# A change to a kernel

A Trainium2 kernel in Tile. Each change is traced through the code before it is run; then its result is given, and at the end why.

## The inputs

From the reference program:

~~~python
kernel_name = 'mk_adj_resnorm_d2_adj_64_6da680'
def setup_inputs(seed: int = 0):
    np.random.seed(seed)
    _w = jnp.asarray
    def _rec_inputs():
        import jax
        import jax.numpy as jnp
        _gk = jax.random.key(seed)
        x = -9.806e-05 + 1 * jax.random.normal(jax.random.fold_in(_gk, 1), (4096, 64), jnp.float32)
        _a = jax.random.bernoulli(jax.random.fold_in(_gk, 2), 0.00390625, (4096, 4096))
        _af = _a.astype(jnp.float32)
        adj = _af
        return x, adj
    x, adj = _rec_inputs()
    def _L0_gnn_setup():
        import jax, jax.numpy as jnp
        import numpy as np
        N, D_IN, D_OUT = (8192, 64, 64)
        MAX_NEIGH = 100
        DECAY = 0.5
        key = jax.random.key(seed)
        k1, k2, k3, k4 = jax.random.split(key, 4)
        stdv = 1.0 / np.sqrt(D_OUT)
        inputs = {'input': jax.random.normal(k1, (N, D_IN), dtype=jnp.float32), 'adj': jax.random.randint(k2, (N, N), 0, 2).astype(jnp.float32), 'weight': jax.random.uniform(k3, (D_IN, D_OUT), minval=-stdv, maxval=stdv, dtype=jnp.float32), 'bias': jax.random.uniform(k4, (D_OUT,), minval=-stdv, maxval=stdv, dtype=jnp.float32)}
        return inputs
    _L0_gnn_all = _L0_gnn_setup()
    _L0_gnn_in = {k: v for k, v in _L0_gnn_all.items() if k in ('weight', 'bias', )}
    del _L0_gnn_all
    def _L1_gnn_setup():
        import jax, jax.numpy as jnp
        import numpy as np
        N, D_IN, D_OUT = (16384, 64, 64)
        AVG_DEG = 32.0
        L2_EPS = 1e-12
        key = jax.random.key(seed)
        kx, ka, kw, kb = jax.random.split(key, 4)
        X = jax.random.normal(kx, (N, D_IN), dtype=jnp.float32)
        adj = (jax.random.uniform(ka, (N, N)) < AVG_DEG / N).astype(jnp.float32)
        bound = 1.0 / np.sqrt(2 * D_IN)
        W = jax.random.uniform(kw, (2 * D_IN, D_OUT), dtype=jnp.float32, minval=-bound, maxval=bound)
        b = jax.random.uniform(kb, (D_OUT,), dtype=jnp.float32, minval=-bound, maxval=bound)
        return {'X': X, 'adj': adj, 'W': W, 'b': b}
    _L1_gnn_all = _L1_gnn_setup()
    _L1_gnn_in = {k: v for k, v in _L1_gnn_all.items() if k in ('W', 'b', )}
    del _L1_gnn_all
    return {
        "x": x,
        "adj": adj,
        "L0_gnn_weight": _L0_gnn_in["weight"],
        "L0_gnn_bias": _L0_gnn_in["bias"],
        "L1_gnn_W": _L1_gnn_in["W"],
        "L1_gnn_b": _L1_gnn_in["b"],
    }
~~~

## The kernel

This version passes the check below.

~~~python
from contextlib import ExitStack
import concourse.bass as bass
import concourse.tile as tile
from concourse import mybir
from concourse.bass import ts
from concourse.masks import make_identity
from concourse._compat import with_exitstack
F32 = mybir.dt.float32
BF16 = mybir.dt.bfloat16
FP16 = mybir.dt.float16
F8 = mybir.dt.float8e4
I16 = mybir.dt.int16
AF = mybir.ActivationFunctionType
ALU = mybir.AluOpType
AX = mybir.AxisListType
PE = mybir.EngineType.PE
ACT = mybir.EngineType.Activation
DVE = mybir.EngineType.DVE
P = 128
R = 512
TB = R // P
KB = 4
MAX_NEIGH = 100
STEP = 128.0
W_EXP = 127 - MAX_NEIGH
LO = 2048.0
LN_EPS = 1e-5
L2_EPS = 1e-12
@with_exitstack
def adj_resnorm_kernel(
    ctx: ExitStack,
    tc: tile.TileContext,
    x: bass.AP,
    adjT: bass.AP,
    w0: bass.AP,
    b0: bass.AP,
    w1: bass.AP,
    b1: bass.AP,
    out: bass.AP,
):
    nc = tc.nc
    D = w0.shape[0]
    NG, NK = adjT.shape[0], adjT.shape[1]
    NB = NK * KB
    PSUM = bass.MemoryType.PSUM
    const = ctx.enter_context(tc.tile_pool(name="const", bufs=1))
    a8p = ctx.enter_context(tc.tile_pool(name="a8", bufs=52))
    wp = ctx.enter_context(tc.tile_pool(name="wp", bufs=2))
    epi = ctx.enter_context(tc.tile_pool(name="epi", bufs=2))
    one = ctx.enter_context(tc.tile_pool(name="one", bufs=2))
    small = ctx.enter_context(tc.tile_pool(name="small", bufs=2))
    ps_v = ctx.enter_context(tc.tile_pool(name="ps_v", bufs=2, space=PSUM))
    ps_a = ctx.enter_context(tc.tile_pool(name="ps_a", bufs=1, space=PSUM))
    ps_m = ctx.enter_context(tc.tile_pool(name="ps_m", bufs=2, space=PSUM))
    chunks = []
    for g in range(NG):
        n = 1 if g == 0 else 2 if g < 4 else 4
        chunks += [[(g, k) for k in range(k0, k0 - n, -1)] for k0 in range(NK - 1, -1, -n)]
    steps = [s for c in chunks for s in c]
    A = [[None] * NK for _ in range(NG)]
    def load(g, k):
        a = a8p.tile([P, KB, R], F8, tag="a8", name=f"a8_{g}_{k}")
        n = 2 if (g, k) == steps[0] else 1
        for h in range(n):
            qs = slice(h * KB // n, (h + 1) * KB // n)
            nc.gpsimd.dma_start(out=a[:, qs, :], in_=adjT[g, k][:, qs, :])
        A[g][k] = a
    loads = iter(steps)
    def load_next(n):
        for _ in range(n):
            s = next(loads, None)
            if s is not None:
                load(*s)
    load_next(1)
    pick = const.tile([P, 2 * NB - 1], BF16, name="pick")
    nc.gpsimd.memset(pick, 0.0)
    nc.gpsimd.memset(pick[:, NB - 1 : NB], 1.0)
    rep = const.tile([P, KB, NB], BF16, name="rep")
    nc.gpsimd.memset(rep, 0.0)
    tri = const.tile([P, P], BF16, name="tri")
    nc.gpsimd.memset(tri, 0.0)
    right = const.tile([P, NB], BF16, name="right")
    nc.gpsimd.memset(right, 0.0)
    def select(t, op, fill, pattern, base=0, slope=-1):
        nc.gpsimd.affine_select(
            out=t, in_=t, compare_op=op, fill=fill, base=base, pattern=pattern, channel_multiplier=slope
        )
    for q in range(KB):
        select(rep, ALU.not_equal, 1.0, [[0, KB], [-1, NB]], base=-q * NB, slope=1)
    select(tri, ALU.is_ge, -STEP, [[1, P]])
    select(tri, ALU.not_equal, STEP * MAX_NEIGH, [[1, P]])
    for q in range(KB):
        select(right[q * NB : (q + 1) * NB], ALU.is_ge, -STEP, [[1, NB]])
    ones = const.tile([P, 1], BF16, name="ones")
    nc.vector.memset(ones, 1.0)
    zero = const.tile([P, 1], F32, name="zero")
    nc.vector.memset(zero, 0.0)
    eps_ln = const.tile([P, 1], F32, name="eps_ln")
    nc.vector.memset(eps_ln, LN_EPS)
    ident = const.tile([P, P], F32, name="ident")
    make_identity(nc, ident)
    w0_sb = const.tile([P, D], F32, name="w0_sb")
    wn_sb = const.tile([P, D], F32, name="wn_sb")
    w1_sb = const.tile([D + 1, 2 * D], F32, name="w1_sb")
    b0_sb = const.tile([P, D], F32, name="b0_sb")
    x1 = const.tile([P, NB, D], F32, name="x1")
    xhl = const.tile([P, NB, 2 * D], FP16, name="xhl")
    def load_weights():
        nc.sync.dma_start(out=w0_sb[0:D, :], in_=w0)
        nc.sync.dma_start(out=w0_sb[D:P, :], in_=w0)
        for bs in x_half:
            nc.sync.dma_start(out=x1[:, bs, :], in_=x[:, bs, :])
        nc.sync.dma_start(out=wn_sb[0:D, :], in_=w1[D : 2 * D, :])
        nc.sync.dma_start(out=wn_sb[D:P, :], in_=w1[D : 2 * D, :])
        nc.sync.dma_start(out=w1_sb[0:D, 0:D], in_=w1[0:D, :])
        nc.sync.dma_start(out=w1_sb[0:D, D : 2 * D], in_=w1[D : 2 * D, :])
        nc.sync.dma_start(out=w1_sb[D : D + 1, 0:D], in_=b1[None, :])
        nc.sync.dma_start(out=b0_sb, in_=b0.partition_broadcast(P))
    x_half = [slice(NB // 2, NB), slice(0, NB // 2)]
    def split_x(bs):
        xr = epi.tile([P, NB // 2, D], F32, tag="xr", bufs=1, name=f"xr_{bs.start}")
        nc.scalar.copy(xhl[:, bs, 0:D], x1[:, bs, :])
        nc.vector.tensor_tensor(xr, x1[:, bs, :], xhl[:, bs, 0:D], ALU.subtract)
        nc.scalar.mul(xhl[:, bs, D : 2 * D], xr, LO)
    def prepare():
        nc.vector.tensor_scalar(w0_sb[0:D, :], w0_sb[0:D, :], 2.0**W_EXP, None, ALU.mult)
        nc.vector.tensor_scalar(w0_sb[D:P, :], w0_sb[D:P, :], 2.0**W_EXP / LO, None, ALU.mult)
        nc.vector.tensor_scalar(wn_sb[D:P, :], wn_sb[D:P, :], 1.0 / LO, None, ALU.mult)
        nc.vector.memset(w1_sb[D : D + 1, D : 2 * D], 0.0)
        nc.vector.tensor_tensor(x1, x1, b0_sb.unsqueeze(1).to_broadcast([P, NB, D]), ALU.add)
    x1hl = const.tile([P, NB, 2 * D], FP16, name="x1hl")
    c1 = const.tile([P, NB, D], F32, name="c1")
    part = [const.tile([P, R], F32, name=f"part_{g}") for g in range(1, NG)]
    deg = [const.tile([P, TB], F32, name=f"deg_{g}") for g in range(NG)]
    least = [const.tile([P, TB], F32, name=f"least_{g}") for g in range(NG)]
    x1T = const.tile([D + 1, R], F32, name="x1T")
    nc.vector.memset(x1T[D : D + 1, :], 1.0)
    cnt = {}
    cs = {}
    near = {}
    counted = set()
    def count(g, k, first, last):
        if first:
            cnt[g] = ps_m.tile([P, R], F32, tag="m", name=f"cnt_{g}_{k}")
        for q in range(KB):
            b = k * KB + q
            nc.tensor.matmul(
                cnt[g][q * NB : (q + 1) * NB, :],
                lhsT=pick[:, NB - 1 - b : 2 * NB - 1 - b],
                rhs=A[g][k][:, q, :],
                start=first,
                stop=last,
            )
        counted.add((g, k))
        if last:
            new = one.tile([P, R], BF16, tag="cs", name=f"cs_{g}_{k}")
            if g in cs:
                nc.vector.tensor_tensor(new, cnt[g], cs[g], ALU.add)
            else:
                nc.vector.tensor_copy(new, cnt[g])
            cs[g] = new
    def spread(g, k):
        pr = ps_m.tile([P, R], F32, tag="m", name=f"rep_{g}_{k}")
        nc.tensor.matmul(pr, lhsT=rep, rhs=cs[g], start=True, stop=True)
        near[g] = epi.tile([P, R], BF16, tag="near", name=f"near_{g}_{k}")
        nc.scalar.copy(near[g], pr)
        if k == 0:
            pd = ps_m.tile([P, TB], F32, tag="m", name=f"deg_{g}")
            for t in range(TB):
                nc.tensor.matmul(pd[:, t : t + 1], lhsT=cs[g][:, ts(t, P)], rhs=ones, start=True, stop=True)
            nc.vector.tensor_scalar(deg[g], pd, 1.0, 1.0, ALU.add, ALU.max)
            nc.vector.tensor_scalar(least[g], deg[g], L2_EPS, None, ALU.mult)
            nc.vector.tensor_tensor(least[g], least[g], least[g], ALU.mult)
    def tri_sums(g, k):
        v = [ps_v.tile([P, 2, R], F32, tag="v", name=f"v_{g}_{k}_{h}") for h in range(2)]
        for q in range(KB):
            nc.tensor.matmul(v[q // 2][:, q % 2, :], lhsT=tri, rhs=A[g][k][:, q, :], start=True, stop=False)
        return v
    def weigh(g, k, v, nr):
        w = wp.tile([P, KB, R], I16, tag="w", name=f"w_{g}_{k}")
        for q in range(KB):
            rows = slice(q * NB, (q + 1) * NB)
            b = k * KB + q
            nc.tensor.matmul(
                v[q // 2][:, q % 2, :],
                lhsT=right[rows, b : b + 1].to_broadcast([NB, P]),
                rhs=nr[rows, :],
                start=False,
                stop=True,
            )
        nc.scalar.activation(w[:, 0:2, :], v[0], AF.Relu)
        nc.vector.tensor_scalar(w[:, 2:4, :], v[1], 0.0, None, ALU.max)
        return w
    def gather(acc, g, k, w):
        for q in range(KB):
            b = k * KB + q
            nc.tensor.matmul(
                acc,
                lhsT=xhl[:, b, :],
                rhs=w[:, q, :].bitcast(BF16),
                start=(k, q) == (NK - 1, 0),
                stop=(k, q) == (0, KB - 1),
            )
    def second(acc, g, bs, first, last):
        for b in bs:
            nc.tensor.matmul(
                acc, lhsT=x1hl[:, b, :], rhs=A[g][b // KB][:, b % KB, :], start=b == first, stop=b == last
            )
    def left_plan(g):
        todo = [b for k in range(g - 2, -1, -1) for b in range(k * KB, (k + 1) * KB)]
        late = list(range((g - 1) * KB, g * KB)) if g else []
        return todo, late
    def root(v, eps, name):
        s = small.tile([P, TB], F32, tag="s", name=f"s_{name}")
        nc.scalar.activation(s, v, AF.Sqrt, bias=eps)
        q = small.tile([P, TB], F32, tag="q", name=f"q_{name}")
        nc.vector.tensor_tensor(q, s, s, ALU.mult)
        nc.vector.scalar_tensor_tensor(q, q, eps, v, ALU.add, ALU.add)
        r = small.tile([P, TB], F32, tag="r", name=f"r_{name}")
        nc.vector.reciprocal(q, q)
        nc.vector.scalar_tensor_tensor(r, s, 2.0, q, ALU.mult, ALU.mult)
        return r
    def moments(y, name):
        st = small.tile([P, TB, 6], F32, tag="st", name=f"st_{name}")
        mv = small.tile([P, TB, 2], F32, tag="mv", name=f"mv_{name}")
        for t in range(TB):
            nc.vector.bn_stats(st[:, t, :], y[:, t, :])
        for t in range(TB):
            nc.vector.bn_aggr(mv[:, t, :], st[:, t, :])
        return mv, root(mv[:, :, 1], eps_ln, name)
    acc0, hT0 = {}, {}
    def first_a(g):
        hT = epi.tile([P, R], F32, tag="hT", name=f"hT0_{g}")
        nc.scalar.copy(hT, acc0[g])
        hT0[g] = hT
    def first_b(g):
        hT = hT0[g]
        pz = ps_m.tile([P, TB, D], F32, tag="m", name=f"pz0_{g}")
        for t in range(TB):
            nc.tensor.matmul(pz[:, t, :], lhsT=hT[:, ts(t, P)], rhs=w0_sb, start=True, stop=True)
        xs = x1[:, ts(g, TB), :]
        y = epi.tile([P, TB, D], F32, tag="y", name=f"y0_{g}")
        nc.vector.tensor_tensor(y, pz, xs, ALU.add)
        mv, rstd = moments(y, f"l0_{g}")
        for t in range(TB):
            nc.vector.tensor_scalar(
                xs[:, t, :], y[:, t, :], mv[:, t, 0:1], rstd[:, t : t + 1], ALU.subtract, ALU.mult
            )
        hl = x1hl[:, ts(g, TB), :]
        nc.scalar.copy(hl[:, :, 0:D], xs)
        xl = epi.tile([P, TB, D], F32, tag="z", name=f"xl_{g}")
        nc.vector.tensor_tensor(xl, xs, hl[:, :, 0:D], ALU.subtract)
        nc.scalar.mul(hl[:, :, D : 2 * D], xl, LO)
    def first_c(g):
        px = ps_m.tile([D, R], F32, tag="m", name=f"px_{g}")
        for t in range(TB):
            nc.tensor.transpose(px[:, ts(t, P)], x1[:, g * TB + t, :], ident)
        nc.scalar.copy(x1T[0:D, :], px)
    def first_d(g):
        p = ps_m.tile([P, TB, 2 * D], F32, tag="m", name=f"pu_{g}")
        for t in range(TB):
            nc.tensor.matmul(p[:, t, :], lhsT=x1T[:, ts(t, P)], rhs=w1_sb, start=True, stop=True)
        t1 = epi.tile([P, TB, D], F32, tag="sq", name=f"t1_{g}")
        nc.vector.tensor_tensor(
            t1, p[:, :, 0:D], deg[g].unsqueeze(2).to_broadcast([P, TB, D]), ALU.mult
        )
        nc.vector.tensor_tensor(c1[:, ts(g, TB), :], p[:, :, D : 2 * D], t1, ALU.add)
    def last_a(g, acc):
        hT = epi.tile([P, R], F32, tag="hT", name=f"hT1_{g}")
        if g:
            nc.vector.tensor_tensor(hT, acc, part[g - 1], ALU.add)
        else:
            nc.vector.tensor_copy(hT, acc)
        return hT
    def last_b(g, hT):
        pz = ps_m.tile([P, TB, D], F32, tag="m", name=f"pz1_{g}")
        for t in range(TB):
            nc.tensor.matmul(pz[:, t, :], lhsT=hT[:, ts(t, P)], rhs=wn_sb, start=True, stop=True)
        z = epi.tile([P, TB, D], F32, tag="z", name=f"z_{g}")
        nc.vector.tensor_tensor(z, pz, c1[:, ts(g, TB), :], ALU.add)
        nc.scalar.activation(z, z, AF.Relu)
        sq = epi.tile([P, TB, D], F32, tag="sq", name=f"sq_{g}")
        nc.scalar.activation(sq, z, AF.Square)
        ss = small.tile([P, TB], F32, tag="ss", name=f"ss_{g}")
        nc.vector.tensor_reduce(ss, sq, AX.X, ALU.add)
        nc.vector.tensor_tensor(ss, ss, least[g], ALU.max)
        rn = root(ss, zero, f"n_{g}")
        y = epi.tile([P, TB, D], F32, tag="y", name=f"y1_{g}")
        nc.vector.tensor_tensor(y, z, rn.unsqueeze(2).to_broadcast([P, TB, D]), ALU.mult)
        nc.gpsimd.tensor_tensor(y, y, x1[:, ts(g, TB), :], ALU.add)
        mv, rstd = moments(y, f"l1_{g}")
        off = small.tile([P, TB], F32, tag="off", name=f"off_{g}")
        nc.vector.scalar_tensor_tensor(off, mv[:, :, 0], -1.0, rstd, ALU.mult, ALU.mult)
        o = epi.tile([P, TB, D], F32, tag="o", name=f"o_{g}")
        for t in range(TB):
            nc.scalar.activation(
                o[:, t, :], y[:, t, :], AF.Identity, bias=off[:, t : t + 1], scale=rstd[:, t : t + 1]
            )
        nc.sync.dma_start(out=out[g], in_=o)
    order = ctx.enter_context(ExitStack())
    order.enter_context(tc.manual_schedule(engines={PE, ACT, DVE}))
    if True:
        idle = const.tile([P, R], BF16, name="idle")
        nc.vector.memset(idle, 0.0)
        pi = ps_m.tile([P, R], F32, tag="m", name="pi")
        for i in range(8):
            nc.tensor.matmul(pi, lhsT=idle[:, 0:P], rhs=idle, start=True, stop=True)
        load_next(3)
        load_weights()
        load_next(4)
        count(0, NK - 1, True, True)
        spread(0, NK - 1)
        held = None
        acc1 = plan = None
        for c, chunk in enumerate(chunks):
            ahead = chunks[c + 1] if c + 1 < len(chunks) else []
            n, m = len(chunk), len(ahead)
            shares = [ahead[i * m // n : (i + 1) * m // n] for i in range(n)]
            if chunk[0][0] > 1:
                for i in range(0, n, 2):
                    shares[i : i + 2] = [shares[i] + shares[i + 1], []]
            nr = near[chunk[0][0]]
            for i, (g, k) in enumerate(chunk):
                load_next(1)
                v = tri_sums(g, k)
                mine = shares[i]
                for s in mine:
                    count(*s, s == ahead[0], s == ahead[-1])
                w = weigh(g, k, v, nr)
                if g == 0 and k > NK - 4:
                    [lambda: split_x(x_half[0]), lambda: split_x(x_half[1]), prepare][NK - 1 - k]()
                if held is not None:
                    hg, hk, _ = held
                    if hk == NK - 1:
                        acc0[hg] = ps_a.tile([P, R], F32, tag="acc0", name=f"acc0_{hg}")
                    gather(acc0[hg], *held)
                    if hk == 0:
                        first_a(hg)
                held = (g, k, w)
                if (g, k) == (0, NK - 4):
                    order.close()
                    order.enter_context(tc.manual_schedule(engines={PE}))
                if g and k == NK - 3:
                    acc1 = ps_a.tile([P, R], F32, tag="acc1", name=f"acc_left_{g}")
                    plan = (g, *left_plan(g))
                    left = g * KB
                    turns = NK
                if plan is not None:
                    pg, todo, late = plan
                    quota = -(-left // turns)
                    turns -= 1
                    bs = []
                    while len(bs) < quota:
                        if todo and (pg, todo[0] // KB) in counted:
                            bs.append(todo.pop(0))
                        elif late and not todo and (pg, k) != (g, NK - 3) and not (pg == g and k > 2):
                            bs.append(late.pop(0))
                        else:
                            break
                    for b in bs:
                        second(acc1, pg, [b], b if left == pg * KB else None, b if left == 1 else None)
                        left -= 1
                    if not left:
                        nc.vector.tensor_copy(part[pg - 1], acc1)
                        plan = None
                if mine and mine[-1] == ahead[-1]:
                    spread(*ahead[-1])
                if g:
                    if k == NK - 2:
                        first_b(g - 1)
                    if k == NK - 4:
                        first_c(g - 1)
                    if k == NK - 5:
                        first_d(g - 1)
        gather(acc0[NG - 1], *held)
        first_a(NG - 1)
        pg, todo, late = plan
        for b in todo + late:
            second(acc1, pg, [b], None, b if left == 1 else None)
            left -= 1
        nc.vector.tensor_copy(part[pg - 1], acc1)
        own = (NG - 1) * KB
        acc = {}
        order = [0, 1] + list(range(NG - 1, 1, -1))
        def right_of(g, bs):
            if g not in acc:
                i = order.index(g)
                pool, tag = (ps_v, "v") if i % 4 < 2 else (ps_a, f"acc{i % 2}")
                acc[g] = pool.tile([P, R], F32, tag=tag, name=f"acc_right_{g}")
            second(acc[g], g, bs, g * KB, NB - 1)
        right_of(0, range(0, own))
        first_b(NG - 1)
        right_of(1, range(KB, own))
        waiting = None
        for i, g in enumerate(order):
            right_of(g, range(own if g < 2 else g * KB, NB))
            if g == 1:
                first_c(NG - 1)
            if waiting is not None:
                last_b(*waiting)
            if g == 1:
                first_d(NG - 1)
            waiting = (g, last_a(g, acc[g]))
        last_b(*waiting)
_INS = ["x", "adjT", "L0_gnn_weight", "L0_gnn_bias", "L1_gnn_W", "L1_gnn_b"]
def kernel(**inputs):
    import numpy as np
    import concourse.bacc as bacc
    from concourse.bass_utils import run_bass_kernel_spmd
    n, d = inputs["x"].shape
    arrays = dict(inputs)
    a = np.asarray(arrays.pop("adj")).reshape(n // R, R, n // (KB * P), KB, P)
    arrays["adjT"] = a.transpose(0, 2, 4, 3, 1)
    arrays["x"] = np.asarray(inputs["x"]).reshape(n // P, P, d).transpose(1, 0, 2)
    nc = bacc.Bacc("TRN2", target_bir_lowering=False, num_devices=1)
    sent, args = {}, []
    for name in _INS:
        v = np.ascontiguousarray(arrays[name])
        sent[f"in_{name}_dram"] = v
        args.append(nc.dram_tensor(f"in_{name}_dram", v.shape, mybir.dt.from_np(v.dtype), kind="ExternalInput").ap())
    args.append(nc.dram_tensor("out_0_dram", (n // R, P, TB, d), F32, kind="ExternalOutput").ap())
    with tile.TileContext(nc) as tc:
        adj_resnorm_kernel(tc, *args)
    r = run_bass_kernel_spmd(nc, [sent], core_ids=[0])
    o = r.results[0]["out_0_dram"]
    return np.ascontiguousarray(o.transpose(0, 2, 1, 3)).reshape(n, d)
~~~

## The check

Each version is built for the chip and then run in the instruction-level simulator with its race detector on. The run must end, and the outputs must be finite and agree with the reference within bounds. A version can fail by a data race, a semaphore race, a deadlock, NaN or inf, wrong values, a read of memory that it has not written, or a refusal by the build. The simulator fills memory that was never written with NaN and refuses most reads of bytes that still belong to an earlier tile. Tile gives a tile its slot at its first write; tiles of one tag take their slots in the order in which the code first writes them, while other ready work may be reordered; a deadlock over slots is found when the kernel is built. The race detector takes semaphore waits and drains, with what follows from them, as order. Queue order serves between TensorE's matmuls and transposes, except in the row-tile case below; on another engine it does not order a compute instruction's write after an earlier compute instruction's read, whatever the distance. It also counts as data races, when nothing orders them, two engines on one PSUM bank and 32-partition quadrant, reads included; two matmuls from different row tiles of one tiling mode into one bank and quadrant; and two Pool instructions in which different Q7 cores both read or both write the same 16 partitions, the cores being counted from each operand's start partition. A wait on an engine's compute instruction covers its earlier compute instructions. Most reads of SBUF or PSUM bytes last written under another tensor's name are refused, padding included.

## Change 1, to the kernel above

~~~diff
--- before.py
+++ after.py
@@ -20,6 +20,7 @@
 R = 512
 TB = R // P
 KB = 4
+H = P // 2
 MAX_NEIGH = 100
 STEP = 128.0
 W_EXP = 127 - MAX_NEIGH
@@ -42,9 +43,11 @@
     D = w0.shape[0]
     NG, NK = adjT.shape[0], adjT.shape[1]
     NB = NK * KB
+    NH = 2 * NB
     PSUM = bass.MemoryType.PSUM
     const = ctx.enter_context(tc.tile_pool(name="const", bufs=1))
-    a8p = ctx.enter_context(tc.tile_pool(name="a8", bufs=52))
+    a16p = ctx.enter_context(tc.tile_pool(name="a16", bufs=13))
+    a8p = ctx.enter_context(tc.tile_pool(name="a8", bufs=NK * (NK + 1) // 2 - 1))
     wp = ctx.enter_context(tc.tile_pool(name="wp", bufs=2))
     epi = ctx.enter_context(tc.tile_pool(name="epi", bufs=2))
     one = ctx.enter_context(tc.tile_pool(name="one", bufs=2))
@@ -58,39 +61,60 @@
         chunks += [[(g, k) for k in range(k0, k0 - n, -1)] for k0 in range(NK - 1, -1, -n)]
     steps = [s for c in chunks for s in c]
     A = [[None] * NK for _ in range(NG)]
+    A8 = [[None] * NK for _ in range(NG)]
     def load(g, k):
-        a = a8p.tile([P, KB, R], F8, tag="a8", name=f"a8_{g}_{k}")
+        a = a16p.tile([P, KB, R], BF16, tag="a16", name=f"a16_{g}_{k}")
         n = 2 if (g, k) == steps[0] else 1
         for h in range(n):
             qs = slice(h * KB // n, (h + 1) * KB // n)
             nc.gpsimd.dma_start(out=a[:, qs, :], in_=adjT[g, k][:, qs, :])
         A[g][k] = a
-    loads = iter(steps)
+    def keep(g, k):
+        if g == NG - 1:
+            A8[g][k] = A[g][k]
+        elif k >= g:
+            a = a8p.tile([P, KB, R], F8, tag="a8", name=f"a8_{g}_{k}")
+            nc.gpsimd.dma_start(out=a, in_=A[g][k])
+            A8[g][k] = a
+    n_loaded = [0]
     def load_next(n):
         for _ in range(n):
-            s = next(loads, None)
-            if s is not None:
-                load(*s)
+            i = n_loaded[0]
+            n_loaded[0] += 1
+            if i < len(steps):
+                load(*steps[i])
+            if 4 <= i < len(steps) + 4:
+                keep(*steps[i - 4])
     load_next(1)
-    pick = const.tile([P, 2 * NB - 1], BF16, name="pick")
+    PW = 2 * NK - 2
+    pick = const.tile([P, PW + 32], BF16, name="pick")
     nc.gpsimd.memset(pick, 0.0)
-    nc.gpsimd.memset(pick[:, NB - 1 : NB], 1.0)
-    rep = const.tile([P, KB, NB], BF16, name="rep")
+    nc.gpsimd.memset(pick[0:H, PW : PW + 1], 1.0)
+    nc.gpsimd.memset(pick[H:P, PW + 1 : PW + 2], 1.0)
+    rep = const.tile([P, 2, NK, 2 * KB], BF16, name="rep")
     nc.gpsimd.memset(rep, 0.0)
-    tri = const.tile([P, P], BF16, name="tri")
+    tri = const.tile([P, H], BF16, name="tri")
     nc.gpsimd.memset(tri, 0.0)
-    right = const.tile([P, NB], BF16, name="right")
+    right = const.tile([P, NH], BF16, name="right")
     nc.gpsimd.memset(right, 0.0)
     def select(t, op, fill, pattern, base=0, slope=-1):
         nc.gpsimd.affine_select(
             out=t, in_=t, compare_op=op, fill=fill, base=base, pattern=pattern, channel_multiplier=slope
         )
     for q in range(KB):
-        select(rep, ALU.not_equal, 1.0, [[0, KB], [-1, NB]], base=-q * NB, slope=1)
-    select(tri, ALU.is_ge, -STEP, [[1, P]])
-    select(tri, ALU.not_equal, STEP * MAX_NEIGH, [[1, P]])
-    for q in range(KB):
-        select(right[q * NB : (q + 1) * NB], ALU.is_ge, -STEP, [[1, NB]])
+        for c in range(2):
+            select(
+                rep[q * 32 : (q + 1) * 32, c, :, 2 * q : 2 * q + 2],
+                ALU.not_equal,
+                1.0,
+                [[-2, NK], [-1, 2]],
+                slope=1,
+            )
+    for c in range(2):
+        rows = slice(c * H, (c + 1) * H)
+        select(tri[rows], ALU.is_ge, -STEP, [[1, H]])
+        select(tri[rows], ALU.not_equal, STEP * MAX_NEIGH, [[1, H]])
+        select(right[rows], ALU.is_ge, -STEP, [[1, NH]])
     ones = const.tile([P, 1], BF16, name="ones")
     nc.vector.memset(ones, 1.0)
     zero = const.tile([P, 1], F32, name="zero")
@@ -130,7 +154,7 @@
         nc.vector.tensor_tensor(x1, x1, b0_sb.unsqueeze(1).to_broadcast([P, NB, D]), ALU.add)
     x1hl = const.tile([P, NB, 2 * D], FP16, name="x1hl")
     c1 = const.tile([P, NB, D], F32, name="c1")
-    part = [const.tile([P, R], F32, name=f"part_{g}") for g in range(1, NG)]
+    part = [const.tile([P, R], F32, name=f"part_{g}") for g in range(1, NG - 1)]
     deg = [const.tile([P, TB], F32, name=f"deg_{g}") for g in range(NG)]
     least = [const.tile([P, TB], F32, name=f"least_{g}") for g in range(NG)]
     x1T = const.tile([D + 1, R], F32, name="x1T")
@@ -138,20 +162,17 @@
     cnt = {}
     cs = {}
     near = {}
-    counted = set()
     def count(g, k, first, last):
         if first:
             cnt[g] = ps_m.tile([P, R], F32, tag="m", name=f"cnt_{g}_{k}")
         for q in range(KB):
-            b = k * KB + q
             nc.tensor.matmul(
-                cnt[g][q * NB : (q + 1) * NB, :],
-                lhsT=pick[:, NB - 1 - b : 2 * NB - 1 - b],
+                cnt[g][q * 32 : (q + 1) * 32, :],
+                lhsT=pick[:, PW - 2 * k : PW - 2 * k + 32],
                 rhs=A[g][k][:, q, :],
                 start=first,
                 stop=last,
             )
-        counted.add((g, k))
         if last:
             new = one.tile([P, R], BF16, tag="cs", name=f"cs_{g}_{k}")
             if g in cs:
@@ -171,25 +192,30 @@
             nc.vector.tensor_scalar(deg[g], pd, 1.0, 1.0, ALU.add, ALU.max)
             nc.vector.tensor_scalar(least[g], deg[g], L2_EPS, None, ALU.mult)
             nc.vector.tensor_tensor(least[g], least[g], least[g], ALU.mult)
-    def tri_sums(g, k):
-        v = [ps_v.tile([P, 2, R], F32, tag="v", name=f"v_{g}_{k}_{h}") for h in range(2)]
-        for q in range(KB):
-            nc.tensor.matmul(v[q // 2][:, q % 2, :], lhsT=tri, rhs=A[g][k][:, q, :], start=True, stop=False)
-        return v
-    def weigh(g, k, v, nr):
+    def weigh(g, k, nr):
         w = wp.tile([P, KB, R], I16, tag="w", name=f"w_{g}_{k}")
-        for q in range(KB):
-            rows = slice(q * NB, (q + 1) * NB)
-            b = k * KB + q
-            nc.tensor.matmul(
-                v[q // 2][:, q % 2, :],
-                lhsT=right[rows, b : b + 1].to_broadcast([NB, P]),
-                rhs=nr[rows, :],
-                start=False,
-                stop=True,
-            )
-        nc.scalar.activation(w[:, 0:2, :], v[0], AF.Relu)
-        nc.vector.tensor_scalar(w[:, 2:4, :], v[1], 0.0, None, ALU.max)
+        halves = [slice(0, H), slice(H, P)]
+        for i in range(2):
+            v = ps_v.tile([P, 2, R], F32, tag="v", name=f"v_{g}_{k}_{i}")
+            for turn in range(2):
+                for r in range(2):
+                    q = (turn + r) % 2
+                    for tr in (True, False):
+                        c = r if tr else 1 - r
+                        b = k * KB + 2 * i + q
+                        nc.tensor.matmul(
+                            v[halves[c], q, :],
+                            lhsT=tri[halves[r], :]
+                            if tr
+                            else right[halves[r], 2 * b + c : 2 * b + c + 1].to_broadcast([H, H]),
+                            rhs=A[g][k][halves[r], 2 * i + q, :] if tr else nr[halves[r], :],
+                            start=turn == 0,
+                            stop=turn == 1,
+                        )
+            if i == 0:
+                nc.scalar.activation(w[:, 0:2, :], v, AF.Relu)
+            else:
+                nc.vector.tensor_scalar(w[:, 2:4, :], v, 0.0, None, ALU.max)
         return w
     def gather(acc, g, k, w):
         for q in range(KB):
@@ -201,15 +227,11 @@
                 start=(k, q) == (NK - 1, 0),
                 stop=(k, q) == (0, KB - 1),
             )
-    def second(acc, g, bs, first, last):
+    def second(acc, mask, bs, first, last):
         for b in bs:
             nc.tensor.matmul(
-                acc, lhsT=x1hl[:, b, :], rhs=A[g][b // KB][:, b % KB, :], start=b == first, stop=b == last
-            )
-    def left_plan(g):
-        todo = [b for k in range(g - 2, -1, -1) for b in range(k * KB, (k + 1) * KB)]
-        late = list(range((g - 1) * KB, g * KB)) if g else []
-        return todo, late
+                acc, lhsT=x1hl[:, b, :], rhs=mask[b // KB][:, b % KB, :], start=b == first, stop=b == last
+            )
     def root(v, eps, name):
         s = small.tile([P, TB], F32, tag="s", name=f"s_{name}")
         nc.scalar.activation(s, v, AF.Sqrt, bias=eps)
@@ -267,7 +289,7 @@
         nc.vector.tensor_tensor(c1[:, ts(g, TB), :], p[:, :, D : 2 * D], t1, ALU.add)
     def last_a(g, acc):
         hT = epi.tile([P, R], F32, tag="hT", name=f"hT1_{g}")
-        if g:
+        if 0 < g < NG - 1:
             nc.vector.tensor_tensor(hT, acc, part[g - 1], ALU.add)
         else:
             nc.vector.tensor_copy(hT, acc)
@@ -311,7 +333,7 @@
         count(0, NK - 1, True, True)
         spread(0, NK - 1)
         held = None
-        acc1 = plan = None
+        acc1 = None
         for c, chunk in enumerate(chunks):
             ahead = chunks[c + 1] if c + 1 < len(chunks) else []
             n, m = len(chunk), len(ahead)
@@ -322,49 +344,49 @@
             nr = near[chunk[0][0]]
             for i, (g, k) in enumerate(chunk):
                 load_next(1)
-                v = tri_sums(g, k)
                 mine = shares[i]
-                for s in mine:
-                    count(*s, s == ahead[0], s == ahead[-1])
-                w = weigh(g, k, v, nr)
+                def counts():
+                    for s in mine:
+                        count(*s, s == ahead[0], s == ahead[-1])
+                def sums():
+                    if held is not None:
+                        hg, hk, _ = held
+                        if hk == NK - 1:
+                            acc0[hg] = ps_a.tile([P, R], F32, tag="acc0", name=f"acc0_{hg}")
+                        gather(acc0[hg], *held)
+                        if hk == 0:
+                            first_a(hg)
+                if g:
+                    counts()
+                w = weigh(g, k, nr)
+                if not g:
+                    counts()
+                    sums()
                 if g == 0 and k > NK - 4:
                     [lambda: split_x(x_half[0]), lambda: split_x(x_half[1]), prepare][NK - 1 - k]()
-                if held is not None:
-                    hg, hk, _ = held
-                    if hk == NK - 1:
-                        acc0[hg] = ps_a.tile([P, R], F32, tag="acc0", name=f"acc0_{hg}")
-                    gather(acc0[hg], *held)
-                    if hk == 0:
-                        first_a(hg)
+                if 0 < g < NG - 1:
+                    lefts = []
+                    if k < g - 1:
+                        lefts.append(k)
+                    if k == min(2, g - 1):
+                        lefts.append(g - 1)
+                    for j in lefts:
+                        if acc1 is None:
+                            acc1 = ps_a.tile([P, R], F32, tag="acc1", name=f"acc_left_{g}")
+                            first = j * KB
+                        bs = range(j * KB, (j + 1) * KB)
+                        second(acc1, A[g], bs, first, bs[-1] if k == 0 and j == lefts[-1] else None)
+                    if k == 0:
+                        nc.vector.tensor_copy(part[g - 1], acc1)
+                        acc1 = None
+                if mine and mine[-1] == ahead[-1]:
+                    spread(*ahead[-1])
+                if g:
+                    sums()
                 held = (g, k, w)
                 if (g, k) == (0, NK - 4):
                     order.close()
                     order.enter_context(tc.manual_schedule(engines={PE}))
-                if g and k == NK - 3:
-                    acc1 = ps_a.tile([P, R], F32, tag="acc1", name=f"acc_left_{g}")
-                    plan = (g, *left_plan(g))
-                    left = g * KB
-                    turns = NK
-                if plan is not None:
-                    pg, todo, late = plan
-                    quota = -(-left // turns)
-                    turns -= 1
-                    bs = []
-                    while len(bs) < quota:
-                        if todo and (pg, todo[0] // KB) in counted:
-                            bs.append(todo.pop(0))
-                        elif late and not todo and (pg, k) != (g, NK - 3) and not (pg == g and k > 2):
-                            bs.append(late.pop(0))
-                        else:
-                            break
-                    for b in bs:
-                        second(acc1, pg, [b], b if left == pg * KB else None, b if left == 1 else None)
-                        left -= 1
-                    if not left:
-                        nc.vector.tensor_copy(part[pg - 1], acc1)
-                        plan = None
-                if mine and mine[-1] == ahead[-1]:
-                    spread(*ahead[-1])
                 if g:
                     if k == NK - 2:
                         first_b(g - 1)
@@ -372,28 +394,24 @@
                         first_c(g - 1)
                     if k == NK - 5:
                         first_d(g - 1)
+        load_next(4)
         gather(acc0[NG - 1], *held)
         first_a(NG - 1)
-        pg, todo, late = plan
-        for b in todo + late:
-            second(acc1, pg, [b], None, b if left == 1 else None)
-            left -= 1
-        nc.vector.tensor_copy(part[pg - 1], acc1)
         own = (NG - 1) * KB
         acc = {}
-        order = [0, 1] + list(range(NG - 1, 1, -1))
+        order = [0, 1] + list(range(2, NG))
         def right_of(g, bs):
             if g not in acc:
                 i = order.index(g)
                 pool, tag = (ps_v, "v") if i % 4 < 2 else (ps_a, f"acc{i % 2}")
                 acc[g] = pool.tile([P, R], F32, tag=tag, name=f"acc_right_{g}")
-            second(acc[g], g, bs, g * KB, NB - 1)
+            second(acc[g], A8[g], bs, g * KB if g < NG - 1 else 0, NB - 1)
         right_of(0, range(0, own))
         first_b(NG - 1)
         right_of(1, range(KB, own))
         waiting = None
         for i, g in enumerate(order):
-            right_of(g, range(own if g < 2 else g * KB, NB))
+            right_of(g, range(own if g < 2 else g * KB if g < NG - 1 else 0, NB))
             if g == 1:
                 first_c(NG - 1)
             if waiting is not None:
~~~

### Trace

1. Hunks in order, with NG = NK = 8, NB = 32, NH = 64, H = 64, PW = 14.
- Pools: `a16` with 13 slots, `a8` with 35.
- `load` casts into BF16 `a16` tiles. `keep` copies them to FP8 `a8` by an SBUF-to-SBUF DMA, four loads behind.
- `pick` [128,46], `rep` [128,2,8,8], `tri` [128,64] and `right` [128,64] are built on partition slices.
- `part` shrinks to 6 tiles.
- `count` uses a new `pick` window.
- `tri_sums` is folded into `weigh`, as 64×64 matmuls into tag `v`.
- `second` takes a mask list; `left_plan` is removed.
- `last_a` skips `part` for g = 7.
- The main loop is reordered and has a new `acc1` plan.
- Tail: `load_next(4)`, `order` = 0..7, and `A8` as the mask.

2. Does SBUF hold it? Bytes per partition:
- `a16` 13×4096 = 53248; `a8` 35×2048 = 71680
- const about 51136 (x1, xhl, x1hl, c1 32768; part 12288; x1T 2048; idle 1024; the rest about 3000)
- `wp` 8192; `epi` 18432; `one` 2048; `small` about 600

The total is about 205300. The Trainium skill, "SBUF — State Buffer", puts the usable size near 208 KiB = 212992. Over 7 KiB remains. The PSUM pools are unchanged at 4+2+2 banks.

3. Do the slot counts suffice? `keep` allocates for k ≥ g and g ≤ 6: 8+7+6+5+4+3+2 = 35, which equals `bufs`.
Eight loads precede the loop, so step i loads tile i+8, which finds a slot free once the tiles up to i−5 are released. The latest reader of an `a16` tile in groups 0..6 is `lefts.append(g - 1)`. For g = 6, `A[6][5]` is read at k = 2, three steps after its own step, inside the margin of five.
`keep` of tile i−5 was written at load i−1, ahead of load i+8. Tiles 56..63 stay live to the end.
`keep` runs for counter values 4..67, and the counter reaches 72 in the loop. Every `A8[g][k≥g]` is therefore set, and the tail `load_next(4)` emits nothing. No slot cycle appears.

4. Is the `keep` DMA legal? It is `nc.gpsimd.dma_start(out=a, in_=A[g][k])`, BF16 to FP8 with values 0 and 1. It is issued from the same queue as the casting loads, covers the whole tile, and Tile makes it wait on the load. The values are exact in FP8.

5. Are the constants right?
- `pick[0:H, 14]` = 1 and `pick[H:P, 15]` = 1. The window starts at 14−2k, so the ones fall at local columns 2k and 2k+1. For k = 7 the window is 0..32, for k = 0 it is 14..46, both in bounds. Row q·32+2k+j of `cnt` counts half j of block 4k+q. Rows 16..31 of each quadrant are written as zero, so `deg` stays right.
- `rep`: the fill lands where p−2k−j = 0, at column c·64+8k+2q+j = c·64+2b+j. `near` holds the 64 half-counts twice.
- `right[p,h]` = −128 for p > h within each half. `tri` has −128 below the diagonal and 12800 on it, per half.

All four tiles are first memset in full. The slice writes overlap those memsets, so Tile tracks them as dependent. The instructions starting at partitions 32, 64 and 96 use different Q7 cores than their full-width neighbours on other tensors. Whether the Pool rule counts those pairs is not settled by the printed lines; if it does, the class is also a data race.

6. `weigh` by hand, first call (g,k) = (0,7), i = 0. `v` is [128,2,512] F32, so q = 0 is bank X and q = 1 is bank Y. The row tile is `halves[r]`, the start partition of `lhsT` and `rhs`. The column tile is `halves[c]`.

| # | turn | r | q | operand | c | writes |
|---|---|---|---|---|---|---|
| 1 | 0 | 0 | 0 | tri | 0 | X, 0–63 |
| 2 | 0 | 0 | 0 | right | 1 | X, 64–127 |
| 3 | 0 | 1 | 1 | tri | 1 | Y, 64–127 |
| 4 | 0 | 1 | 1 | right | 0 | Y, 0–63 |
| 5 | 1 | 0 | 1 | tri | 0 | Y, 0–63 |
| 6 | 1 | 0 | 1 | right | 1 | Y, 64–127 |
| 7 | 1 | 1 | 0 | tri | 1 | X, 64–127 |
| 8 | 1 | 1 | 0 | right | 0 | X, 0–63 |

Values: each region gets one `start` matmul and one accumulate, one `tri` term and one `right` term. The `start` matmuls within a bank fall on different quadrants, so none clears another's bits. Executed in order, the sums are correct.

7. Are those writes ordered? #4 writes Y 0–63 from row tile 1. #5 follows at once and accumulates onto Y 0–63 from row tile 0. Both are 64×64, the same tiling mode. The pairs #3/#6, #2/#7 and #1/#8 have the same form.
The Trainium skill, "PSUM — Partial Sum Buffer", states that different row tiles cannot access one bank at the same time, that software must synchronise them, and that such writes into one bank and quadrant raise the collision error.
Tile gives two TensorE instructions queue order only, and `manual_schedule` fixes queue order as well. The check does not accept queue order across row tiles. No wait or drain is written between turn 0 and turn 1, and every input of #5 (`tri`, `A[0][7]`) was already needed by #1.
The removed code sent each 32-row tile to its own bank `v[q // 2][:, q % 2, :]`, after full-array `tri` matmuls of another tiling mode. That separation is gone. The conflict exists on every schedule, at the first `weigh`.

8. Remaining: the `acc1` plan.
- g = 1: k = 0 gives [0].
- g = 2: k = 1 gives [1], k = 0 gives [0].
- g = 6: k = 4, 3, then [2,5], then 1, 0, which is blocks 0..5 once each.

`first` matches only the first block, and the stop falls at k = 0. `x1hl` of group g−1 is written by `first_b(g - 1)` at k = 6, before k ≤ 2. `part[g - 1]` for g = 1..6 uses indices 0..5. Each read has its writer.

9. Remaining: the reordering. At (0,7) `held` is None and `split_x(x_half[0])` fills blocks 16..31. At (0,6) `gather` reads blocks 28..31. The lower half is split at k = 6, long before it is gathered. Two `w` tiles are live at once, against `bufs=2`. An open `cnt` leaves one `m` slot for `first_b`, `first_c` and `first_d`. In the tail, g = 7 sums blocks 0..31 with `first` = 0 and needs no `part`, while the other groups read `A8[g][k≥g]` only.

10. Weighing: space, slots, operands and arithmetic give no ground for a refusal, a deadlock or wrong values. The certain fault is the row-tile conflict of step 7, met in the first `weigh`. The possible Pool finding of step 5 would come earlier and falls in the same class. The forecast is a data race on a PSUM bank and quadrant of `v`.

Verdict before the run: it fails with a data race (chance of passing: 17 in 100).

### Result

The version failed with a data race.

~~~text
PsumBankConflict: PSUM bank conflict (core 0): PE WRITE(v_0_7_0_244) and the earlier PE WRITE(v_0_7_0_244) both use PSUM bank 1, partitions 0-31, and nothing orders them: the earlier instruction is PE instruction #34 and engine PE is only synchronized with PE instructions through #26. PSUM collision: two Tensor Engine matmuls from different row tiles (stationary operands at SBUF partitions 64 and 0, tiling mode 64x64) write the same PSUM bank quadrant (partitions 0-63 and 0-63) without ordering. The PE array runs different row tiles of one tiling mode concurrently; on trn2 this is NRT error 1004 (PSUM_COLLISION) at 4 or more fp32 columns per matmul and silently wrong sums at 1-2 columns.
Prior Instruction I-248 :  PE Matmult out=[dt.float32@v_0_7_0_244_set+512:[[1024, 64], [1, 512]]] in=[dt.bfloat16@near_0_7_237_set+32768:[[512, 64], [1, 512]], dt.bfloat16@right_96_set+4154:[[64, 64], [0, 64]]] start_tensor_calc=True stop_tensor_calc=False tile_size=(64, 64) tile_position=(64, 0) ldweights=False 
Current Instruction I-249 :  PE Matmult out=[dt.float32@v_0_7_0_244_set+512:[[1024, 64], [1, 512]]] in=[dt.bfloat16@a16_0_7_85_set+512:[[2048, 64], [1, 512]], dt.bfloat16@tri_94_set:[[64, 64], [1, 64]]] start_tensor_calc=False stop_tensor_calc=True tile_size=(64, 64) tile_position=(0, 0) ldweights=False 
~~~

## Trying a fix

Step 7 found it: prior I-248, operand partition 64, and current I-249, partition 0, are its #4 and #5 in `v_0_7_0_244`, bank 1. Each half needs one row tile. `near` and `right` repeat all half-counts, so `c = r` works; start and stop must then follow `tr`.

~~~diff
--- before.py
+++ after.py
@@ -202,5 +202,5 @@
                     q = (turn + r) % 2
                     for tr in (True, False):
-                        c = r if tr else 1 - r
+                        c = r
                         b = k * KB + 2 * i + q
                         nc.tensor.matmul(
@@ -210,6 +210,6 @@
                             else right[halves[r], 2 * b + c : 2 * b + c + 1].to_broadcast([H, H]),
                             rhs=A[g][k][halves[r], 2 * i + q, :] if tr else nr[halves[r], :],
-                            start=turn == 0,
-                            stop=turn == 1,
+                            start=tr,
+                            stop=not tr,
                         )
             if i == 0:
~~~

Every output half now takes its `tri` and its `right` matmul from the row tile of the same number, in queue order. The two row tiles share a bank only in different quadrants, so neither collides nor clears the other's bits. Tiles, slots and space stay as built. The 64 by 64 form is kept. The remaining risk is a second fault in the unrun keeping DMAs, the `acc1` plan or the tail; a pass is likely. Chance of passing: 87 in 100.

The patched version passed the check.

The pass confirms that giving each output half its own row tile removes the reported conflict, with correct values; it was not run on a chip. No order is added. Only `near` repeats the half-counts; `right` repeats the weights that select them. One row tile for each half is one remedy, not the only one: a wait between the two row tiles' writes would also order them. Given up are the crossed tiles from `1 - r`: only (0, 0) and (64, 64) remain, so four tiles can no longer overlap. The forecast's "unrun keeping DMAs" is not shown: five `keep` calls precede the first `weigh`. No hunk was tested alone.

## Why change 1 failed

The deciding rule is in the Trainium skill, "PSUM — Partial Sum Buffer": matmuls from different row tiles of one tiling mode may not write one bank and quadrant at the same time, and software must order them. A chip would be harmed: that page reports the collision error at 4 or more fp32 columns, and these write 512 (not run on a chip). Before the change, each 32-row tile had its own bank, `v[q // 2][:, q % 2, :]`.

The trace in hindsight. Step 7 decided it, with the table of step 6. The Pool doubt of step 5 was left open and is settled for the check: the patched version keeps those lines and passes. Step 5's fills rested on an assumed `affine_select` convention, with the channel counted from the slice start, which is not printed; the patched version's values support it. Step 6's "the sums are correct" was not tested in that order of writes. The pairs #3/#6, #2/#7 and #1/#8 share the form and were not reported; the patch removes them too. It leaves both row tiles in each bank, on different quadrants. The check allows that, while the vendor's sentence that step 7 retells speaks of the whole bank.

To carry over. When a change splits matmuls into row tiles, list the stationary operand's start partition and the output bank and quadrant for each matmul. Check that no bank and quadrant is written from two row tiles of one tiling mode without a wait or a drain between them.
